# A change to a kernel

A Trainium2 kernel in raw Bass. Each change is traced through the code before it is run; then its result is given, and at the end why.

## The inputs

The reference program's inputs, by name, type and shape:

~~~text
x: float32 [16, 56, 128]
ctx_1024: float32 [16, 1500, 128]
L0_attn_Wqk_t: float32 [128, 128]
L0_attn_Wv_t: float32 [128, 128]
L0_attn_Wo_t: float32 [128, 128]
L0_attn_tau_t: float32 [16, 1, 1]
L0_attn_Wqk_c: float32 [128, 128]
L0_attn_Wv_c: float32 [128, 128]
L0_attn_Wo_c: float32 [128, 128]
L0_attn_tau_c: float32 [8, 1, 1]
L0_attn_ln1_w: float32 [128]
L0_attn_ln1_b: float32 [128]
L0_attn_ln2_w: float32 [128]
L0_attn_ln2_b: float32 [128]
L0_attn_gamma1: float32 [128]
L0_attn_gamma2: float32 [128]
L0_xattn_wq: float32 [128, 128]
L0_xattn_bq: float32 [128]
L0_xattn_wk: float32 [128, 128]
L0_xattn_bk: float32 [128]
L0_xattn_wv: float32 [128, 128]
L0_xattn_bv: float32 [128]
L0_xattn_wo: float32 [128, 128]
L0_xattn_bo: float32 [128]
L0_ffn_gate_w: float32 [8, 128]
L0_ffn_wg: float32 [8, 512, 128]
L0_ffn_wu: float32 [8, 512, 128]
L0_ffn_wd: float32 [8, 128, 512]
~~~

## The kernel

This version passes the check below. Parts that the changes do not touch are left out, as marked.

~~~python
from contextlib import ExitStack
import numpy as np
import concourse.bass as bass
from concourse import mybir
F32 = mybir.dt.float32
F32R = mybir.dt.float32r
ALU = mybir.AluOpType
ACT = mybir.ActivationFunctionType
AX = mybir.AxisListType
B, N, D, S = 16, 56, 128, 1500
H, DH = 16, 8
CH, CD = 8, 16
E, I = 8, 512
EPS = 1e-5
PAIRS = B // 2
PITCH = 64
HQ = H * N
HALF = HQ // 2
KT, KR = 12, S // 12
# ... lines 20 to 23 left out
GH = 4
GROUPS = H // GH
SHIFT_ROW = 3 * GH * DH
BLOCK = 32
BLOCKS = D // BLOCK
OFF_BLOCK = 1e30
TILE = 256
# ... lines 31 to 40 stand in the diff
ROWS = ["gamma1", "gamma2", "bv", "bo"]
COLS = ["ln1_w", "ln1_b", "ln2_w", "ln2_b", "bq", "bk", "tau_t", "tau_c"]
class Steps:
    def __init__(self, engine, sem):
        self.engine, self.sem, self.n = engine, sem, 0
    def mark(self, instruction):
        instruction.then_inc(self.sem, 1)
        self.n += 1
    def wait(self):
        self.engine.wait_ge(self.sem, self.n)
# ... lines 51 to 53 left out
def shape_constants():
    row = np.arange(128)
    ident = np.eye(128)
    head = (row[:, None] // DH == np.arange(H)[None, :]) * 1.0
    den = (row[:, None] == 32 * (row[None, :] // 32) + 16) * 1.0
    quarter = (row[:, None] // DH % 4 == np.arange(4)[None, :]) * 1.0
    block = np.where(row[:, None] % BLOCK // CD == np.arange(BLOCK)[None, :] // CD, 0.0, OFF_BLOCK)
# ... lines 61 to 67 stand in the diff
    parts = {"ident": ident, "den": den, "block": block,
             "ones": np.ones((128, 128)), "head": head, "quarter": quarter, "before": before, "valid": valid, "lower": lower,
             "ids": ids, "pads": pads, "expert": expert}
    at, lots, n = {}, [], 0
    for name, a in parts.items():
        at[name] = (n, a.shape[1])
        lots.append(a.astype(np.float32))
        n += a.shape[1]
    return np.concatenate(lots, axis=1), at
def build(nc, x_in, ctx_in, mats_in, rows_in, cols_in, gate_in, consts_in, const_at, wgu_in, wd_in, slots_in, out):
    ctx = ExitStack()
    with ctx:
        def sb(name, shape, dt=F32):
            return ctx.enter_context(nc.sbuf_tensor(name, shape, dt))
        def sem(name):
# ... lines 83 to 88 stand in the diff
        cols = sb("cols", [128, len(COLS)])
        gate = sb("gate", [128, E])
        consts = sb("consts", [128, consts_in.shape[1]])
        MAT = {n: mats[:, k, :] for k, n in enumerate(MATS[S1_MATS:])}
        ROW = {n: rows[:, k, :] for k, n in enumerate(ROWS)}
        COL = {n: cols[:, k:k + 1] for k, n in enumerate(COLS)}
        C = {n: consts[:, a:a + w] for n, (a, w) in const_at.items()}
# ... lines 96 to 111 left out
        slots_cleared = sem("slots_cleared")
# ... lines 113 to 127 left out
        def take_moments(step, src):
            step.mark(take_stats(src, range(PAIRS)))
            step.wait()
            join_stats(range(PAIRS))
        def layernorm(dve, step, number, src, dst, ready):
            take_moments(step, src)
            dve.wait_ge(rstd_ready, number + 1)
            normed(dst, src, rstd, ready)
        def power(pool, number, dst, factor, added, pairs=slice(0, PAIRS)):
            nc.gpsimd.tensor_scalar(dst[:, pairs], moments[:, pairs, 1], factor, added, ALU.mult, ALU.add
                                    ).then_inc(eps_added, 1)
            pool.wait_ge(eps_added, number + 2)
            nc.gpsimd.tensor_tensor(dst[:, pairs], dst[:, pairs], minus_half[:, pairs], ALU.pow).then_inc(rstd_ready, 1)
        def layernorm_power(pool, number, pairs=slice(0, PAIRS)):
            pool.wait_ge(moments_ready, number)
# ... lines 143 to 152 left out
        def later(n, first):
            return not isinstance(n, int) or n >= first
# ... lines 155 to 158 left out
        max_turn = sb("max_turn", [128, 2, 128])
# ... lines 160 to 170 left out
        pv_done = sem("pv_done")
        cleared = sem("cleared")
        MISC = PS[:, 7, :]
# ... lines 174 to 177 left out
        def project_keys(pe, b, j, u, c, bank=MISC):
# ... lines 179 to 182 left out
        def project_values(pe, b, j, u, c, bank=MISC):
# ... lines 184 to 190 left out
        def read_keys(act, b, j, u, c, bank=MISC):
# ... lines 192 to 198 left out
            nc.scalar.activation(k_hi[:, j, k], bank[:, 0:KW], ACT.Identity, bias=COL["bk"]).then_inc(k_hi_ready, 1)
            nc.scalar.activation(k_full[:, k], bank[:, 0:KW], ACT.Identity, bias=COL["bk"]).then_inc(k_ready, 1)
# ... lines 201 to 208 left out
        def read_values(dve, b, j, c, bank=MISC):
            dve.wait_ge(v_projected, KC * b + c + 1)
            if c == 0 and later(b, 2):
                dve.wait_ge(pv_done, KT * (b - 1))
            nc.vector.tensor_tensor(
# ... lines 214 to 216 left out
                .broadcast_to([KR, 4, H // 2, 2 * DH]), ALU.add).then_inc(v_ready, 1)
# ... lines 218 to 222 left out
        with s1:
# ... lines 224 to 300 left out
            QUARTER_MASK = C["quarter"].unsqueeze(2).broadcast_to([128, GH, N])
            with nc.Block() as block:
                @block.sync
                def _(sp):
                    sp.dma_start(X[:, :, :], x_in).then_inc(x_loaded, 16)
# ... lines 306 to 310 left out
                    sp.dma_start(gate[:, :], gate_in).then_inc(weights_loaded, 16)
                    load_ctx(sp, 0, 0)
                    load_ctx(sp, 1, 1)
                    sp.dma_start(slots.rearrange("(p a) c -> p (a c)", p=128), slots_in.rearrange("(p a) c -> p (a c)", p=128)
                                 ).then_inc(slots_cleared, 16)
                @block.gpsimd
                def _(pool):
                    nc.gpsimd.memset(minus_half[:, :], -0.5).then_inc(eps_added, 1)
                    nc.gpsimd.memset(max_turn[:, :, :], 0.0)
# ... lines 320 to 325 left out
                    def blocks(p, j):
                        if later(p, 2):
                            pool.wait_ge(logits_done, p - 1)
                        if later(p, 2):
# ... lines 330 to 355 left out
                    nc.gpsimd.memset(gram_left[PITCH // 2:PITCH, :, :], 0.0).then_inc(left_filled, 1)
# ... lines 357 to 451 left out
                def _(dve):
# ... lines 453 to 494 left out
                    def normalise(p, j):
                        dve.wait_ge(exp_ready, p + 1)
                        tile = by_head(probs[:, p % PROBS, :])
                        nc.vector.tensor_reduce(out=row_sum[:, j, :], in_=tile, axis=AX.X, op=ALU.add).then_inc(sum_done, 1)
# ... lines 499 to 515 left out
                    for p in range(PAIRS):
# ... lines 517 to 522 left out
                        if p + 2 == PAIRS:
# ... lines 524 to 527 left out
                            step.wait()
                            join_stats(range(FRONT_PAIRS))
                    def norm_tokens(number, pairs):
                        dve.wait_ge(rstd_ready, number + 1)
# ... lines 532 to 542 left out
                    step.wait()
# ... lines 544 to 556 left out
                    def shift_gram(c):
# ... lines 558 to 562 left out
                        step.wait()
                        step.mark(nc.vector.tensor_reduce(out=least, in_=part, axis=AX.X, op=ALU.min))
                        step.wait()
                        nc.vector.tensor_tensor(part, part, least.unsqueeze(2).broadcast_to(half_of), ALU.subtract
                                                ).then_inc(gram_shift, 1)
                    def weights_of(c):
# ... lines 569 to 571 left out
                        step.wait()
                        step.mark(nc.vector.reciprocal(total, total))
                        step.wait()
# ... lines 575 to 591 left out
                    step.wait()
# ... lines 593 to 600 left out
                def _(pe):
                    def turn_tokens(number, c):
                        pe.wait_ge(y_ready, 2 * number + c + 1)
                        for p in range(4):
                            last = nc.tensor.transpose(PS[:, c, 128 * p:128 * p + 128], Y[:, 4 * c + p, :], C["ident"])
# ... lines 606 to 770 left out
        def load_expert(sp, e, j, gate_up, down):
            sp.dma_start(gate_up, wgu_in[bass.ds(e, 1), :, :].rearrange("a p n -> p (a n)")
                         ).then_inc(gate_up_loaded[j], 16)
            sp.dma_start(down, wd_in[bass.ds(e, 1), :, :, :].rearrange("a p t n -> p (a t) n")
# ... lines 775 to 778 left out
        with s2, s3:
# ... lines 780 to 786 stand in the diff
            HALF_ROWS = HALF_TILES[0].stop
# ... lines 788 to 799 left out
            def bank_turns():
                bank_of, uses = {}, 0
                for t in range(KT):
                    first, second, third = max_chunks(t)
                    before = [("max", n) for n in first]
                    for name, slots in (("key", KEY_SLOTS), ("value", VALUE_SLOTS), ("out", [OUT_SLOT]), ("turn", TURN_SLOTS)):
                        if t in slots:
                            before.append((name, slots.index(t)))
# ... lines 808 to 812 left out
            BANK_OF = bank_turns()
            def bank(name, n):
# ... lines 815 to 822 stand in the diff
            k_stack = sb2("k_stack", [SHIFT_ROW + 1, 2, GROUPS, S], F32R)
# ... lines 824 to 831 left out
            neg_rows = sb2("neg_rows", [HALF_ROWS, 2, 2, 128], F32R)
            heads_sum = sb2("heads_sum", [128, 4 * N])
            heads_inverse = sb2("heads_inverse", [128, 4 * N])
            heads_out2 = sb2("heads_out2", [128, 4, 2, PITCH])
            TILES, ROWS_RING = E + EXTRA, 4
            HP = PAIRS // 2
            s2.close()
            def sb3(name, shape, dt=F32):
                return s3.enter_context(nc.sbuf_tensor(name, shape, dt))
# ... lines 841 to 858 left out
            more_before = sb3("more_before", [128, E, E])
            begin = sb3("begin", [128, E])
            end = sb3("end", [128, E])
            base = sb3("base", [128, E])
            inside = sb3("inside", [128, EXTRA, E])
            below = sb3("below", [128, EXTRA, E])
            place = sb3("place", [128, EXTRA, E])
            number = sb3("number", [128, 2, EXTRA])
            table = sb3("table", [128, 2, EXTRA], U32)
            more_gate_up = sb3("more_gate_up", [128, 2 * I])
            more_down = sb3("more_down", [128, IT, D])
            tokens = sb3("tokens", [128, ROWS_RING, 2, WIDTH])
            tokensT = sb3("tokensT", [128, 2, TILE])
# ... lines 872 to 877 stand in the diff
            y3_ready = sem("y3_ready")
# ... lines 879 to 887 left out
            rows_doubled = sem("rows_doubled")
# ... lines 889 to 895 stand in the diff
            gate_done = sem("gate_done")
            gated_ready = sem("gated_ready")
            up_done = sem("up_done")
# ... lines 899 to 905 stand in the diff
            ROUTE_BANK, COUNT_BANK = FREE
            ROUTED = [slice(0, PAIRS - 1), slice(PAIRS - 1, PAIRS)]
# ... lines 908 to 925 left out
            max_turned = sem("max_turned")
            rows_ready = sem("rows_ready")
# ... lines 928 to 937 left out
            x2_ready = sem("x2_ready")
# ... lines 939 to 948 left out
            with nc.Block() as block:
                @block.sync
                def _(sp):
                    def load_stack(b, j):
                        if isinstance(b, int) and b < 2:
                            sp.wait_ge(k_lo_ready, KC * (b + 1))
                        else:
                            sp.wait_ge(s_done, KT * (b - 1))
# ... lines 957 to 966 left out
                    def load_shift(b, j, a):
                        sp.wait_ge(rows_ready, 2 * b + a + 1)
                        for r, t in enumerate(range(HALF_TILES[a].start, HALF_TILES[a].stop)):
                            sp.dma_start(q_stack[SHIFT_ROW:SHIFT_ROW + 1, j, 128 * t:128 * t + 128].bitcast(F32),
                                         neg_rows[r:r + 1, j, a, :].bitcast(F32)).then_inc(shift_loaded[j], 16)
# ... lines 972 to 975 left out
                    sp.dma_start(k_stack[SHIFT_ROW:SHIFT_ROW + 1, :, :, :].rearrange("p j g k -> p (j g) k").bitcast(F32),
                                 ones_row.unsqueeze(1).broadcast_to([1, 2 * GROUPS, S])).then_inc(ones_loaded, 16)
# ... lines 978 to 982 left out
                    load_copies(slice(2, B), copies_loaded)
                    def period(b, j, u):
# ... lines 985 to 992 left out
                        if isinstance(b, int) and b == B - 3:
                            sp.wait_ge(k_projected, KC * B)
# ... lines 995 to 1010 stand in the diff
                        sp.wait_ge(down_done, 2 * (n - 2))
                        load_expert(sp, e, n % 3, GATE_UP[n % 3], DOWN[n % 3])
                    sp.wait_ge(placed, 16 * 2 * PAIRS)
                    for n in range(ROWS_RING - 1):
# ... lines 1015 to 1017 left out
                        load_tokens(n, n * REGION)
# ... lines 1019 to 1027 stand in the diff
                    pool.wait_ge(rstd_ready, 5)
                    nc.gpsimd.memset(ones_row, 1.0).then_inc(ones_ready, 1)
                    pool.wait_ge(ones_ready, 1)
                    nc.gpsimd.memset(heads_out2[:, :, :, N:PITCH], 0.0).then_inc(pads_cleared, 1)
                    pool.wait_ge(pads_cleared, 1)
                    layernorm_power(pool, 5, slice(1, PAIRS))
# ... lines 1034 to 1045 left out
                    def stack_queries(b, j):
                        lay = [SHIFT_ROW, GROUPS, GH, N]
# ... lines 1048 to 1070 left out
                    nc.gpsimd.tensor_tensor(X[:, :, :], X[:, :, :], ROW["bo"].unsqueeze(1).broadcast_to([128, PAIRS, D]),
                                            ALU.add).then_inc(o_scaled, 1)
                    def period(b, j, u):
                        if exists(b + 1, B):
                            if later(b, 1):
                                pool.wait_ge(s_done, KT * b)
# ... lines 1077 to 1083 left out
                        if isinstance(b, int) and b == 0:
# ... lines 1085 to 1093 stand in the diff
                                    slot_rows[:, k, p, :], None).then_inc(placed, 16)
                    layernorm_power(pool, 6, slice(0, PAIRS - 1))
                    pool.wait_ge(y3_ready, 2)
                    pool.wait_ge(s_done, KT * (B - 1))
                    nc.gpsimd.tensor_copy(slot_rows[:, 1, 0:PAIRS - 1, 0:D], slot_rows[:, 0, 0:PAIRS - 1, 0:D]
# ... lines 1099 to 1119 stand in the diff
                        act.wait_ge(y2_turned, c + 1)
                        nc.scalar.copy(dst, src).then_inc(y2_copied, 1)
                    nc.scalar.copy(wk_hi[:, :], MAT["wk"]).then_inc(wk_split, 1)
                    read_keys(act, 1, 1, 0, 0, FIRST_KEY_BANKS[0])
                    copy_y2(0, T[:, 0:2 * PITCH], PS[:, 1, 0:2 * PITCH])
# ... lines 1125 to 1127 left out
                    for p in range(1, PAIRS):
                        last = nc.scalar.activation(Y2[:, p, :], X[:, p, :], ACT.Identity, bias=mean_shift[:, p:p + 1],
# ... lines 1130 to 1132 left out
                    for c, part in enumerate(REST):
                        copy_y2(c + 1, T[:, part], PS[:, 6:8, :].rearrange("p a n -> p (a n)")[:, part])
                    for c, part in enumerate(REST):
# ... lines 1136 to 1140 left out
                    def negate_rows(b, j, u, a):
                        if a == 0 and later(b, 2):
# ... lines 1143 to 1149 stand in the diff
                            act.wait_ge(pv_done, KT * b + t - RING + 1)
                        nc.scalar.activation(P[:, t % RING, :].rearrange("p (a n) -> p a n", a=2),
                                             PS[0:KR, 2 * (t % 2):2 * (t % 2) + 2, 0:HALF], ACT.Exp).then_inc(p_ready, 1)
                    def copy_sums(b):
                        act.wait_ge(pv_done, KT * (b + 1))
# ... lines 1155 to 1158 left out
                    def exp_weights(c):
                        act.wait_ge(route_shifted, c + 1)
                        own = weight[:, ROUTED[c], :]
                        nc.scalar.activation(own, own, ACT.Exp).then_inc(route_exp, 1)
                    def period(b, j, u):
                        for t in range(KT):
# ... lines 1165 to 1167 left out
                            if exists(b + 2, B) and t in KEY_SLOTS:
                                c = KEY_SLOTS.index(t)
                                read_keys(act, b + 2, j, u + 1, c, bank("key", c))
                            if exists(b + 1, B) and t in TURN_SLOTS:
                                negate_rows(b + 1, 1 - j, u if j == 0 else u + 1, TURN_SLOTS.index(t))
                            if t == SUMS_SLOT and later(b, 1):
# ... lines 1174 to 1179 left out
                        nc.scalar.activation(gated[:, n % 2, 2 * q:2 * q + 2, :], PS[:, q, :].rearrange("p (t n) -> p t n", t=2),
                                             ACT.Silu).then_inc(gated_ready, 1)
# ... lines 1182 to 1188 stand in the diff
                    copy_sums(B - 1)
                    act.wait_ge(y3_ready, 3)
                    nc.scalar.copy(slot_rows[:, 1, PAIRS - 1, 0:D], slot_rows[:, 0, PAIRS - 1, 0:D]).then_inc(rows_doubled, 1)
                    exp_weights(1)
                    nc.scalar.activation(gated[:, 1, 0, 0:1], C["ones"][:, 0:1], ACT.Silu)
                    for n in range(TILES):
# ... lines 1195 to 1198 left out
                    weigh_results(TILES - 1)
                @block.vector
                def _(dve):
                    step = steps_of["dve"].again(dve)
                    step.mark(take_stats(X, range(1)))
                    step.wait()
# ... lines 1205 to 1210 left out
                    step.wait()
                    join_stats(range(1, PAIRS))
                    first = slice(0, 2 * PITCH)
# ... lines 1214 to 1216 left out
                    step.wait()
                    step.mark(nc.vector.tensor_copy(q_hi[:, first], q_all[:, first]))
                    step.wait()
                    for a in range(2):
                        heads = slice(H // 2 * a, H // 2 * a + H // 2)
                        lay = [128, H // 2, N]
# ... lines 1223 to 1233 left out
                    def join_max(b, a):
                        tiles = HALF_TILES[a]
                        dve.wait_ge(max_taken, QT7 * KC * b + tiles.stop * KC)
                        if later(b, 1):
                            dve.wait_ge(max_turned, 2 * b)
                        nc.vector.tensor_reduce(out=max_turn[:, a, 0:tiles.stop - tiles.start], in_=chunk_max[:, tiles, :],
                                                axis=AX.X, op=ALU.max).then_inc(max_ready, 1)
# ... lines 1241 to 1258 left out
                    def residual(u):
                        dve.wait_ge(out_done, u + 1)
                        nc.vector.tensor_tensor(X[:, bass.ds(u, 1), :], X[:, bass.ds(u, 1), :],
                                                OUT2.unsqueeze(1), ALU.add).then_inc(x2_ready, 1)
                    def norm_stats(pairs):
                        step.mark(take_stats(X, pairs))
                        step.wait()
# ... lines 1266 to 1271 left out
                    def copy_turned(g):
                        pairs = NORM_GROUPS[g][1]
# ... lines 1274 to 1276 left out
                    def route(c):
                        pairs = ROUTED[c]
# ... lines 1279 to 1286 left out
                        step.wait()
# ... lines 1288 to 1293 left out
                        step.wait()
                        before = C["before"].rearrange("p (e f) -> p e f", e=E).unsqueeze(1).broadcast_to(all_pairs)
                        step.mark(nc.vector.tensor_tensor(tie, tie, before, ALU.mult))
                        step.wait()
                        step.mark(nc.vector.tensor_tensor(beat, beat, tie, ALU.add))
                        step.wait()
                        step.mark(nc.vector.tensor_reduce(out=rank[:, pairs, :], in_=beat, axis=AX.X, op=ALU.add))
                        step.wait()
                        last = nc.vector.tensor_scalar(either[:, pairs, :], rank[:, pairs, :], 2.0, C["valid"], ALU.is_lt, ALU.mult)
                        if c == 0:
                            step.mark(nc.vector.tensor_scalar(so_far[:, 0, :], C["expert"], REGION / 128, None, ALU.mult))
                            for p in range(1, PAIRS):
                                step.wait()
                                last = nc.vector.tensor_tensor(so_far[:, p, :], so_far[:, p - 1, :], either[:, p - 1, :], ALU.add)
                                step.mark(last) if p + 1 < PAIRS else last.then_inc(choice_ready, 1)
# ... lines 1309 to 1314 left out
                        step.wait()
# ... lines 1316 to 1319 left out
                        step.wait()
                        step.mark(nc.vector.tensor_reduce(out=share[:, :, pairs], in_=shares[:, :, pairs, :], axis=AX.X, op=ALU.add))
                        step.wait()
                        step.mark(nc.vector.tensor_tensor(share_sum[:, pairs], share[:, 0, pairs], share[:, 1, pairs], ALU.add))
                        step.wait()
                        step.mark(nc.vector.tensor_scalar(share_sum[:, pairs], share_sum[:, pairs], 1e-30, None, ALU.max))
                        step.wait()
                        step.mark(nc.vector.reciprocal(share_sum[:, pairs], share_sum[:, pairs]))
                        step.wait()
# ... lines 1329 to 1334 left out
                        step.wait()
# ... lines 1336 to 1338 left out
                        step.wait()
                        nc.vector.tensor_tensor(slot_index[:, :, pairs], spot[:, :, pairs],
                                                C["pads"].rearrange("p (k a) -> p k a", k=2)[:, :, pairs], ALU.add
                                                ).then_inc(slots_ready, 1)
                    def plan_extras():
                        region = C["expert"]
                        step.mark(nc.vector.scalar_tensor_tensor(count[:, :], region, -float(REGION), count[:, :], ALU.mult, ALU.add))
                        step.wait()
                        step.mark(nc.vector.tensor_scalar(more[:, :], count[:, :], float(TILE), None, ALU.is_gt))
                        for m in range(2, REGION // TILE):
                            step.wait()
                            step.mark(nc.vector.scalar_tensor_tensor(more[:, :], count[:, :], float(m * TILE), more[:, :],
                                                                     ALU.is_gt, ALU.add))
                        step.wait()
                        before = C["before"].rearrange("p (e f) -> p e f", e=E)
                        step.mark(nc.vector.tensor_tensor(more_before[:, :, :], before, more[:, :].unsqueeze(1).broadcast_to([128, E, E]),
                                                          ALU.mult))
                        step.wait()
                        step.mark(nc.vector.tensor_reduce(out=begin[:, :], in_=more_before[:, :, :], axis=AX.X, op=ALU.add))
                        step.wait()
                        nc.vector.tensor_tensor(end[:, :], begin[:, :], more[:, :], ALU.add)
                        step.mark(nc.vector.tensor_scalar(base[:, :], region, float(REGION), float(TILE - BLANK), ALU.mult, ALU.add))
                        step.wait()
                        step.mark(nc.vector.scalar_tensor_tensor(base[:, :], begin[:, :], -float(TILE), base[:, :], ALU.mult, ALU.add))
                        lay = [128, EXTRA, E]
                        turn = C["expert"][:, 0:EXTRA].unsqueeze(2).broadcast_to(lay)
# ... lines 1365 to 1387 stand in the diff
                    dve.wait_ge(wk_split, 1)
# ... lines 1389 to 1391 left out
                    def period(b, j, u):
                        for t in range(KT):
                            first, second, third = max_chunks(t)
                            mb, mj = max_batch(b, j, t)
                            if exists(mb, B):
                                take_chunks(mb, mj, first)
                            if exists(b + 1, B) and t in VALUE_SLOTS:
                                c = VALUE_SLOTS.index(t)
                                read_values(dve, b + 1, 1 - j, c, bank("value", c))
# ... lines 1401 to 1410 left out
                            if isinstance(b, int) and b == B - 2 and t == OUT_SLOT:
                                dve.wait_ge(x2_ready, PAIRS - 1)
# ... lines 1413 to 1423 left out
                    dve.wait_ge(x2_ready, PAIRS)
# ... lines 1425 to 1429 left out
                    def copy_tokens(n):
# ... lines 1431 to 1433 left out
                        nc.vector.tensor_copy(tokensT[:, n % 2, :], PS[:, 4 + n % 2, 0:TILE]).then_inc(tokens_copied, 1)
# ... lines 1435 to 1443 left out
                    for n in range(TILES):
                        if n + 1 < TILES:
                            copy_tokens(n + 1)
                        for q in range(2):
# ... lines 1448 to 1453 stand in the diff
                    def first_key(c):
# ... lines 1455 to 1458 left out
                    nc.tensor.transpose(PS[:, 1, 0:2 * PITCH], Y2[:, 0, :], C["ident"]).then_inc(y2_turned, 1)
                    pe.wait_ge(y2_copied, 1)
                    nc.tensor.matmul(PS[:, 0, 0:2 * PITCH], MAT["wq"], T[:, 0:2 * PITCH], start=True, stop=True
# ... lines 1462 to 1478 left out
                    def take_bank(index, released):
                        if index in last_use:
                            pe.wait_ge(*last_use[index])
                        last_use[index] = released
                    def max_scores(b, j, n):
                        if n == 0:
                            if later(b, 1):
# ... lines 1486 to 1490 left out
                        if later(b, 1):
                            take_bank(max_bank(b, n), (max_taken, QT7 * KC * b + n + 1))
# ... lines 1493 to 1496 left out
                                pe.wait_ge(max_taken, n - 3)
# ... lines 1498 to 1510 stand in the diff
                            pe.wait_ge(q_stacked, b + 1)
                            pe.wait_ge(shift_loaded[j], 16 * QT7 * (u + 1))
                        if later(b, 1) or t >= 2:
                            pe.wait_ge(p_ready, KT * b + t - 1)
                        if t == KT - 1 and exists(b + 2, B):
# ... lines 1516 to 1523 left out
                    def weigh(b, j, t):
                        pe.wait_ge(p_ready, KT * b + t + 1)
# ... lines 1526 to 1536 left out
                        last.then_inc(pv_done, 1)
# ... lines 1538 to 1545 left out
                    def project_out(u):
                        pe.wait_ge(o_scaled, 2 * u + 3)
                        take_bank(BANK_OF["out", 0], (x2_ready, u + 1))
# ... lines 1549 to 1552 left out
                    for n in range(QT7 * KC):
                        max_scores(0, 0, n)
                        if n == TURN_REST:
                            turn_rest()
# ... lines 1557 to 1564 stand in the diff
                    for n in range(AHEAD):
                        max_scores(1, 1, n)
                    pe.wait_ge(ones_loaded, 16)
                    pe.wait_ge(wk_split, 2)
                    def turn_group(g):
                        pe.wait_ge(y3_ready, g + 1)
                        take_bank(NORM_BANKS[g], (y3_copied, g + 1))
                        for i, p in enumerate(NORM_GROUPS[g][1]):
                            last = nc.tensor.transpose(PS[:, NORM_BANKS[g], 128 * i:128 * i + 128], slot_rows[:, 0, p, 0:D], C["ident"])
                        last.then_inc(y3_turned, 1)
                    def route_logits(c):
                        pe.wait_ge(y3_copied, (2, 3)[c])
                        take_bank(ROUTE_BANK, (logits_read, c + 1))
# ... lines 1578 to 1598 left out
                    def period(b, j, u):
# ... lines 1600 to 1602 left out
                        for t in range(KT):
                            first, second, third = max_chunks(t)
# ... lines 1605 to 1609 left out
                            if exists(b + 2, B) and t in KEY_SLOTS:
# ... lines 1611 to 1614 left out
                                k = slice(KW * c, KW * c + KW)
                                three_passes(bank("key", c)[:, 0:KW], wk_hi[:, :], wk_lo[:, :], ctx_hi[:, k], ctx_lo[:, k]
                                             ).then_inc(k_projected, 1)
                            if exists(b + 1, B) and t in VALUE_SLOTS:
                                c = VALUE_SLOTS.index(t)
                                take_bank(BANK_OF["value", c], (v_ready, KC * (b + 1) + c + 1))
                                project_values(pe, b + 1, 1 - j, u if j == 0 else u + 1, c, bank("value", c))
                            if later(b, 1):
                                if t == DEN_SLOT:
                                    denominators(b - 1)
# ... lines 1625 to 1631 stand in the diff
                            if t in WEIGH_SLOTS:
                                q = WEIGH_SLOTS.index(t) - 1
                                for w in range(QUAD):
                                    if q >= 0:
                                        weigh(b, j, QUAD * q + w)
                                    elif later(b, 1):
                                        weigh(b - 1, 1 - j, KT - QUAD + w)
# ... lines 1639 to 1651 left out
                    def turn_tokens(n):
                        r = n % ROWS_RING
                        pe.wait_ge(tokens_loaded[r], 16 * (n // ROWS_RING + 1))
# ... lines 1655 to 1657 left out
                            last = nc.tensor.transpose(PS[:, 4 + n % 2, 128 * a:128 * a + 128], tokens[:, r, a, 0:D], C["ident"])
# ... lines 1659 to 1689 left out
def lay_out(a):
# ... lines 1691 to 1695 left out
    wo_t = a["L0_xattn_wo"].T.reshape(2, 4, 2, DH, D)
    wo = np.zeros((2, 2, 4, 32, D), f)
# ... lines 1698 to 1700 left out
    wo = wo.reshape(4, 128, D)
    mats = [a["L0_attn_" + n] for n in MATS[:6]] + [a["L0_xattn_" + n].T for n in MATS[6:9]] + list(wo)
    mats = np.ascontiguousarray(np.stack(mats, axis=1))
    rows = np.stack([a["L0_attn_gamma1"], a["L0_attn_gamma2"], a["L0_xattn_bv"], a["L0_xattn_bo"]])
    rows = np.ascontiguousarray(np.broadcast_to(rows, (128, 4, D)))
    cols = np.stack([a["L0_attn_ln1_w"], a["L0_attn_ln1_b"], a["L0_attn_ln2_w"], a["L0_attn_ln2_b"],
                     a["L0_xattn_bq"], a["L0_xattn_bk"],
# ... lines 1708 to 1725 stand in the diff
    from concourse.bass_utils import run_bass_kernel_spmd
    nc = bacc.Bacc("TRN2", target_bir_lowering=False, num_devices=1)
    arrays = lay_out(inputs)
    program(nc, arrays)
    got = run_bass_kernel_spmd(nc, [arrays], core_ids=[0]).results[0]["out"]
    halves = [got[PITCH * e:PITCH * e + N] for e in range(2)]
    return np.ascontiguousarray(np.stack(halves, axis=0).transpose(2, 0, 1, 3)).reshape(B, N, D)
~~~

## The check

Each version is built for the chip and then run in the instruction-level simulator with its race detector on. The run must end, and the outputs must be finite and agree with the reference within bounds. A version can fail by a data race, a semaphore race, a deadlock, NaN or inf, wrong values, a read of memory that it has not written, or a refusal by the build. The simulator fills memory that was never written with NaN and refuses most reads of bytes that still belong to an earlier tile. The race detector takes semaphore waits and drains, with what follows from them, as order. Queue order serves between TensorE's matmuls and transposes, except in the row-tile case below; on another engine it does not order a compute instruction's write after an earlier compute instruction's read, whatever the distance. It also counts as data races, when nothing orders them, two engines on one PSUM bank and 32-partition quadrant, reads included; two matmuls from different row tiles of one tiling mode into one bank and quadrant; and two Pool instructions in which different Q7 cores both read or both write the same 16 partitions, the cores being counted from each operand's start partition. A wait on an engine's compute instruction covers its earlier compute instructions. Most reads of SBUF or PSUM bytes last written under another tensor's name are refused, padding included.

## Change 1, to the kernel above

~~~diff
--- before.py
+++ after.py
@@ -31,10 +31,9 @@
 EXTRA = (2 * B * N - 1) // TILE
 REGION = -(-B * N // TILE) * TILE
 BLANK = E * REGION
-DUMP = BLANK + TILE
+DUMP = BLANK + EXTRA * TILE
 SLOTS = DUMP + 2 * PAIRS * 2 * (PITCH - N)
 WIDTH = D + 2
-UNUSED = TILE // PAIRS - 2 * (PITCH - N)
 U32 = mybir.dt.uint32
 MATS = ["Wqk_t", "Wv_t", "Wo_t", "Wqk_c", "Wv_c", "Wo_c", "wq", "wk", "wv", "wo0", "wo1", "wo2", "wo3"]
 S1_MATS = 6
@@ -61,7 +60,7 @@
     before = np.broadcast_to((np.arange(E)[None, :] < np.arange(E)[:, None]) * 1.0, (128, E, E)).reshape(128, -1)
     valid = (row[:, None] % PITCH < N) * 1.0
     lower = (row[:, None] < row[None, :]) * 1.0
-    ids = row[:, None] * PAIRS + np.arange(PAIRS)[None, :]
+    ids = np.concatenate([128 * PAIRS * k + row[:, None] * PAIRS + np.arange(PAIRS)[None, :] for k in range(2)], axis=1)
     spare = np.where(row % PITCH < N, 0, DUMP + 2 * PAIRS * (row // PITCH * (PITCH - N) + row % PITCH - N))
     pads = np.where(valid > 0, 0, spare[:, None] + np.arange(2 * PAIRS)[None, :])
     expert = np.broadcast_to(np.arange(E)[None, :], (128, E))
@@ -83,6 +82,7 @@
             return ctx.enter_context(nc.semaphore(name))
         PS = ctx.enter_context(nc.psum_tensor("PS", [128, 8, 512], F32))
         slots = nc.dram_tensor("slots", (SLOTS, WIDTH), F32, kind="Internal").ap()
+        parts = nc.dram_tensor("parts", (2 * 128 * PAIRS + SLOTS, D), F32, kind="Internal").ap()
         X = sb("X", [128, PAIRS, D])
         mats = sb("mats", [128, len(MATS) - S1_MATS, D])
         rows = sb("rows", [128, len(ROWS), D])
@@ -780,7 +780,7 @@
             EARLY = 8
             MAX_PLACES = [(2, 0, 2), (0, 0, 0), (1, 2, 0), (1, 0, 0), (0, 1, 0), (1, 0, 1),
                           (1, 0, 0), (1, 0, 0), (1, 0, 0), (2, 1, 1), (0, 0, 1), (0, 1, 1)]
-            KEY_SLOTS, VALUE_SLOTS, TURN_SLOTS = [5, 6, 7], [1, 2, 4], [3, 8]
+            KEY_SLOTS, VALUE_SLOTS, TURN_SLOTS = [3, 5, 7], [1, 2, 4], [3, 8]
             SUMS_SLOT, DEN_SLOT, INVERT_SLOTS, SCALE_SLOT, OUT_SLOT = 1, 2, [3, 4], 4, 8
             RING, QUAD, WEIGH_SLOTS = 6, 4, [0, 5, 9]
             HALF_TILES = [slice(0, -(-HALF // 128)), slice(-(-HALF // 128), QT7)]
@@ -815,8 +815,10 @@
                 return PS[:, BANK_OF[name, n], :]
             def max_bank(b, n):
                 return BANK_OF["max", n] if later(b, 1) else 2 + n % 4
-            def turn_bank(b, a):
-                return bank("turn", a) if later(b, 1) else MISC
+            def turn_place(j, a):
+                return BANK_OF["out", 0] if a == 1 and j == 0 else BANK_OF["turn", a]
+            def turn_bank(b, j, a):
+                return PS[:, turn_place(j, a), :] if later(b, 1) else MISC
             q_all = sb2("q_all", [128, B * PITCH])
             Y2 = q_all[:, :].rearrange("p (a d) -> p a d", a=PAIRS)
             q_hi = sb2("q_hi", [128, B * PITCH], F32R)
@@ -872,6 +874,7 @@
             gated = sb3("gated", [128, 2, IT, TILE])
             hidden = sb3("hidden", [128, 2, IT, TILE])
             results = sb3("results", [128, 2, 2, D])
+            both_parts = sb3("both_parts", [128, 2, PAIRS, D])
             T3 = ctxT[:, 0, 0:PAIRS * 128]
             GATE_UP = [w_gate_up[:, 0, :], w_gate_up[:, 1, :], more_gate_up[:, :]]
             DOWN = [w_down[:, 0, :, :], w_down[:, 1, :, :], more_down[:, :, :]]
@@ -889,7 +892,9 @@
             slots_ready = sem("slots_ready")
             placed = sem("placed")
             table_ready = sem("table_ready")
-            x2_stored = sem("x2_stored")
+            stored = sem("stored")
+            summed = sem("summed")
+            parts_loaded = [sem("parts_loaded_0"), sem("parts_loaded_1")]
             tokens_loaded = [sem(f"tokens_loaded_{i}") for i in range(ROWS_RING)]
             tokens_turned = sem("tokens_turned")
             tokens_copied = sem("tokens_copied")
@@ -899,7 +904,7 @@
             hidden_ready = sem("hidden_ready")
             down_done = sem("down_done")
             results_ready = sem("results_ready")
-            added = sem("added")
+            moved = [sem(f"moved_{i}") for i in range(ROWS_RING)]
             NORM_GROUPS = [(0, range(0, HP)), (1, range(HP, PAIRS - 1)), (1, range(PAIRS - 1, PAIRS))]
             FREE = [index for index in TURNING_BANKS if index != BANK_OF["out", 0]]
             NORM_BANKS = [FREE[0], FREE[1], FREE[1]]
@@ -995,16 +1000,12 @@
                             for e in range(2):
                                 load_expert(sp, e, e, GATE_UP[e], DOWN[e])
                     pipelined(sp, period, B)
-                    sp.wait_ge(x2_ready, PAIRS - 1)
-                    sp.dma_start(out[0:128, 0:PAIRS - 1, :], X[:, 0:PAIRS - 1, :]).then_inc(x2_stored, 16)
                     sp.wait_ge(x2_ready, PAIRS)
-                    sp.dma_start(out[0:128, PAIRS - 1:, :], X[:, PAIRS - 1:, :]).then_inc(x2_stored, 16)
-                    sp.dma_start(out[128:, :, :], X[0:UNUSED, :, :]).then_inc(x2_stored, 16)
                     load_expert(sp, 2, 2, GATE_UP[2], DOWN[2])
                     def load_tokens(n, first):
                         r = n % ROWS_RING
                         if n >= ROWS_RING:
-                            sp.wait_ge(added, 32 * (n - ROWS_RING + 1))
+                            sp.wait_ge(moved[r], 32 * (n // ROWS_RING))
                         sp.dma_start(tokens[:, r, :, :], slots[bass.ds(first, TILE), :].rearrange("(a p) c -> p a c", p=128)
                                      ).then_inc(tokens_loaded[r], 16)
                     def load_weights(n, e):
@@ -1019,9 +1020,20 @@
                     sp.wait_ge(table_ready, 1)
                     for x in range(EXTRA):
                         e = sp.value_load(table[0:1, 0, x:x + 1], min_val=0, max_val=E - 1)
-                        first = sp.value_load(table[0:1, 1, x:x + 1], min_val=0, max_val=BLANK)
+                        first = sp.value_load(table[0:1, 1, x:x + 1], min_val=0, max_val=BLANK + x * TILE)
                         load_weights(E + x, e)
                         load_tokens(E + x, first)
+                    for r in range(ROWS_RING):
+                        sp.wait_ge(moved[r], 32 * len(range(r, TILES, ROWS_RING)))
+                    halves = [slice(0, HP), slice(HP, PAIRS)]
+                    by_rank = parts[0:2 * 128 * PAIRS, :].rearrange("(k p a) d -> p k a d", k=2, a=PAIRS)
+                    for h, pairs in enumerate(halves):
+                        for k in range(2):
+                            sp.dma_start(both_parts[:, k, pairs, :], by_rank[:, k, pairs, :]).then_inc(parts_loaded[h], 16)
+                    for h, pairs in enumerate(halves):
+                        sp.wait_ge(summed, h + 1)
+                        sp.dma_start(out[:, pairs, :], X[:, pairs, :]).then_inc(stored, 16)
+                    sp.wait_ge(stored, 16 * len(halves))
                 @block.gpsimd
                 def _(pool):
                     layernorm_power(pool, 4, slice(0, 1))
@@ -1085,9 +1097,8 @@
                             pool.wait_ge(copies_loaded, 16 * STACK_DMAS)
                     split_context(2, 0, 1)
                     pipelined(pool, period, B)
-                    def place_rows(c):
-                        pool.wait_ge(slots_ready, c + 1)
-                        for p in range(ROUTED[c].start, ROUTED[c].stop):
+                    def place_rows(c, pairs):
+                        for p in pairs:
                             for k in range(2):
                                 nc.gpsimd.indirect_dma_start(
                                     slots, bass.IndirectOffsetOnAxis(ap=slot_index[:, k, p:p + 1], axis=0),
@@ -1099,21 +1110,20 @@
                                           ).then_inc(rows_doubled, 1)
                     pool.wait_ge(rows_doubled, 1)
                     pool.wait_ge(slots_cleared, 16)
-                    place_rows(0)
+                    pool.wait_ge(pv_done, KT * B)
+                    pool.wait_ge(slots_ready, 1)
+                    place_rows(0, range(0, 3))
                     layernorm_power(pool, 7, slice(PAIRS - 1, PAIRS))
+                    place_rows(0, range(3, PAIRS - 1))
                     pool.wait_ge(rows_doubled, 2)
-                    place_rows(1)
-                    pool.wait_ge(x2_stored, 48)
-                    every_row = out.rearrange("p a d -> (p a) d")
+                    pool.wait_ge(slots_ready, 2)
+                    place_rows(1, range(PAIRS - 1, PAIRS))
                     for n in range(TILES):
                         pool.wait_ge(results_ready, 2 * (n + 1))
-                        if n >= 1:
-                            pool.wait_ge(added, 32 * n)
                         for a in range(2):
                             row = tokens[:, n % ROWS_RING, a, D + 1:D + 2].bitcast(U32)
-                            nc.gpsimd.indirect_dma_start(every_row, bass.IndirectOffsetOnAxis(ap=row, axis=0),
-                                                         results[:, n % 2, a, :], None, compute_op=ALU.add).then_inc(added, 16)
-                    pool.wait_ge(added, 32 * TILES)
+                            nc.gpsimd.indirect_dma_start(parts, bass.IndirectOffsetOnAxis(ap=row, axis=0),
+                                                         results[:, n % 2, a, :], None).then_inc(moved[n % ROWS_RING], 16)
                 @block.scalar
                 def _(act):
                     def copy_y2(c, dst, src):
@@ -1143,7 +1153,7 @@
                             act.wait_ge(shift_loaded[j], 16 * QT7 * u)
                         act.wait_ge(max_turned, 2 * b + a + 1)
                         r = slice(0, HALF_TILES[a].stop - HALF_TILES[a].start)
-                        nc.scalar.mul(neg_rows[r, j, a, :], turn_bank(b, a)[r, 0:128], -1.0).then_inc(rows_ready, 1)
+                        nc.scalar.mul(neg_rows[r, j, a, :], turn_bank(b, j, a)[r, 0:128], -1.0).then_inc(rows_ready, 1)
                     def exps(b, t):
                         act.wait_ge(s_done, KT * b + t + 1)
                         if later(b, 1) or t >= RING:
@@ -1182,7 +1192,7 @@
                     def weigh_results(n):
                         act.wait_ge(down_done, 2 * n + 2)
                         if n >= 2:
-                            act.wait_ge(added, 32 * (n - 1))
+                            act.wait_ge(moved[(n - 2) % ROWS_RING], 32 * ((n - 2) // ROWS_RING + 1))
                         for a in range(2):
                             nc.scalar.activation(results[:, n % 2, a, :], PS[:, 6 + n % 2, D * a:D * a + D], ACT.Copy,
                                                  scale=tokens[:, n % ROWS_RING, a, D:D + 1]).then_inc(results_ready, 1)
@@ -1365,23 +1375,24 @@
                         nc.vector.tensor_tensor(inside[:, :, :], turn, begin[:, :].unsqueeze(1).broadcast_to(lay), ALU.is_ge)
                         step.mark(nc.vector.tensor_tensor(below[:, :, :], turn, end[:, :].unsqueeze(1).broadcast_to(lay), ALU.is_lt))
                         step.wait()
-                        nc.vector.tensor_tensor(inside[:, :, :], inside[:, :, :], below[:, :, :], ALU.mult)
-                        step.mark(nc.vector.scalar_tensor_tensor(place[:, :, :], turn, float(TILE),
-                                                                 base[:, :].unsqueeze(1).broadcast_to(lay), ALU.mult, ALU.add))
+                        step.mark(nc.vector.tensor_tensor(inside[:, :, :], inside[:, :, :], below[:, :, :], ALU.mult))
                         step.wait()
                         nc.vector.tensor_tensor(below[:, :, :], inside[:, :, :], region.unsqueeze(1).broadcast_to(lay), ALU.mult)
-                        step.mark(nc.vector.tensor_tensor(place[:, :, :], place[:, :, :], inside[:, :, :], ALU.mult))
+                        step.mark(nc.vector.tensor_tensor(place[:, :, :], inside[:, :, :], base[:, :].unsqueeze(1).broadcast_to(lay), ALU.mult))
                         step.wait()
                         nc.vector.tensor_reduce(out=number[:, 0, :], in_=below[:, :, :], axis=AX.X, op=ALU.add)
                         step.mark(nc.vector.tensor_reduce(out=number[:, 1, :], in_=place[:, :, :], axis=AX.X, op=ALU.add))
                         step.wait()
                         nc.vector.tensor_scalar(table[:, 0, :], number[:, 0, :], 0.0, None, ALU.add)
+                        step.mark(nc.vector.scalar_tensor_tensor(number[:, 1, :], C["expert"][:, 0:EXTRA], float(TILE), number[:, 1, :],
+                                                                 ALU.mult, ALU.add))
+                        step.wait()
                         nc.vector.tensor_scalar(table[:, 1, :], number[:, 1, :], float(BLANK), None, ALU.add).then_inc(table_ready, 1)
                     def last_period(t):
                         if t == 1:
                             copy_turned(0)
                             copy_turned(1)
-                            ids = C["ids"].unsqueeze(1).broadcast_to([128, 2, PAIRS])
+                            ids = C["ids"].rearrange("p (k a) -> p k a", k=2)
                             nc.vector.tensor_copy(slot_rows[:, :, :, D + 1].bitcast(U32), ids)
                         if t == SCALE_SLOT:
                             route(0)
@@ -1448,6 +1459,15 @@
                             multiply(n, q)
                         if n == 1:
                             plan_extras()
+                    for h in range(2):
+                        dve.wait_ge(parts_loaded[h], 32)
+                        pairs = slice(HP * h, HP * h + HP)
+                        for k in range(2):
+                            last = nc.vector.tensor_tensor(X[:, pairs, :], X[:, pairs, :], both_parts[:, k, pairs, :], ALU.add)
+                            if k == 0:
+                                step.mark(last)
+                                step.wait()
+                        last.then_inc(summed, 1)
                 @block.tensor
                 def _(pe):
                     pe.wait_ge(v_ready, KC)
@@ -1498,13 +1518,13 @@
                         t, c = n // KC, n % KC
                         nc.tensor.matmul(PS[:, max_bank(b, n), 0:KW], q_block_hi[:, j, 128 * t:128 * t + 128],
                                          k_hi[:, j, KW * c:KW * c + KW], start=True, stop=True).then_inc(max_scored, 1)
-                    def turn_max(b, a):
+                    def turn_max(b, j, a):
                         pe.wait_ge(max_ready, 2 * b + a + 1)
                         if later(b, 1):
-                            take_bank(BANK_OF["turn", a], (rows_ready, 2 * b + a + 1))
+                            take_bank(turn_place(j, a), (rows_ready, 2 * b + a + 1))
                         elif a == 1:
                             pe.wait_ge(rows_ready, 1)
-                        nc.tensor.transpose(turn_bank(b, a)[:, 0:128], max_turn[:, a, :], C["ident"]).then_inc(max_turned, 1)
+                        nc.tensor.transpose(turn_bank(b, j, a)[:, 0:128], max_turn[:, a, :], C["ident"]).then_inc(max_turned, 1)
                     def scores(b, j, u, t):
                         if t == 0:
                             pe.wait_ge(stack_loaded[j], 16 * STACK_DMAS * (u + 1))
@@ -1557,8 +1577,8 @@
                         if n == PROJECT_REST:
                             project_rest()
                         if n == HALF_TILES[0].stop * KC + 5:
-                            turn_max(0, 0)
-                    turn_max(0, 1)
+                            turn_max(0, 0, 0)
+                    turn_max(0, 0, 1)
                     for index in TURNING_BANKS:
                         last_use[index] = (max_taken, QT7 * KC)
                     pe.wait_ge(rows_ready, 2)
@@ -1625,7 +1645,7 @@
                                 if t == OUT_SLOT and j == 0:
                                     project_out(u - 1)
                             if exists(b + 1, B) and t in TURN_SLOTS:
-                                turn_max(b + 1, TURN_SLOTS.index(t))
+                                turn_max(b + 1, 1 - j, TURN_SLOTS.index(t))
                             if exists(mb, B):
                                 for n in second:
                                     max_scores(mb, mj, n)
@@ -1708,18 +1728,14 @@
                      np.repeat(a["L0_attn_tau_t"].reshape(H), DH), np.repeat(a["L0_attn_tau_c"].reshape(CH), CD)], axis=1)
     wgu = np.concatenate([a["L0_ffn_wg"].transpose(0, 2, 1), a["L0_ffn_wu"].transpose(0, 2, 1)], axis=2)
     wd = a["L0_ffn_wd"].reshape(E, D, IT, 128).transpose(0, 3, 2, 1)
-    row = np.arange(128)
-    pad_rows = row[row % PITCH >= N]
-    pad_ids = (pad_rows[:, None] * PAIRS + np.arange(PAIRS)[None, :]).reshape(-1).astype(np.uint32)
     slots = np.zeros((SLOTS, WIDTH), f)
-    unused = np.concatenate([pad_ids, 128 * PAIRS + np.arange(TILE - len(pad_ids), dtype=np.uint32)])
-    slots[:, D + 1] = unused[np.arange(SLOTS) % TILE].view(f)
+    slots[:, D + 1] = (2 * 128 * PAIRS + np.arange(SLOTS)).astype(np.uint32).view(f)
     return {"slots_in": slots, "x_in": x, "ctx_in": np.ascontiguousarray(a["ctx_1024"].transpose(0, 2, 1)), "mats_in": mats, "rows_in": rows,
             "cols_in": np.ascontiguousarray(cols), "gate_in": np.ascontiguousarray(a["L0_ffn_gate_w"].T),
             "consts_in": shape_constants()[0], "wgu_in": np.ascontiguousarray(wgu), "wd_in": np.ascontiguousarray(wd)}
 def program(nc, arrays):
     args = {k: nc.dram_tensor(k, v.shape, mybir.dt.from_np(v.dtype), kind="ExternalInput").ap() for k, v in arrays.items()}
-    out = nc.dram_tensor("out", (128 + UNUSED, PAIRS, D), F32, kind="ExternalOutput").ap()
+    out = nc.dram_tensor("out", (128, PAIRS, D), F32, kind="ExternalOutput").ap()
     build(nc, const_at=shape_constants()[1], out=out, **args)
 def kernel(**inputs):
     import concourse.bacc as bacc
~~~

### Trace

1. Hunks in order.
 - Constants: `DUMP = BLANK + EXTRA * TILE`; `UNUSED` goes.
 - `ids`: 16 columns, one set per rank k.
 - New internal DRAM tensor `parts`, `(2 * 128 * PAIRS + SLOTS, D)`.
 - `KEY_SLOTS` [5, 6, 7] becomes [3, 5, 7].
 - `turn_place` puts turn a=1, j=0 in the "out" bank.
 - New SBUF `both_parts`, 8 KiB per partition.
 - `x2_stored` and `added` go; `stored`, `summed`, `parts_loaded`, `moved` come.
 - sync: early stores go; ring waits on `moved[r]`; a new bound for `first`; final load of `parts` and store of `out`.
 - gpsimd: `place_rows` split, a wait on `pv_done`, plain scatter into `parts` in place of an accumulate into `out`.
 - scalar: `turn_bank` takes j; `weigh_results` waits on `moved`.
 - vector: `plan_extras` rearranged, `ids` view, final sums into X.
 - tensor: `turn_max` takes j.
 - host: new slot ids; `out` is (128, PAIRS, D).

2. Sizes. EXTRA = 1791 // 256 = 6, REGION = 4 * 256 = 1024, BLANK = 8192, DUMP = 9728, SLOTS = 9728 + 256 = 9984. The split by 128 gives a = 78, so the clearing DMA divides. `parts` has 2048 + 9984 = 12032 rows. The largest scatter index is 2048 + 9983 = 12031, in bounds.

3. `plan_extras`. For an extra x of expert e, `base` is 1024e + 256 - 8192 - 256*begin. The mask keeps `base`, the reduction gives that one value, and the new `scalar_tensor_tensor` adds 256x. Adding BLANK gives 1024e + 256 + 256(x - begin). With no expert inside, the result is 8192 + 256x, which equals the new `max_val`; x = 5 ends at 9728 = DUMP. Does the in-place update of `number[:, 1, :]` race? It is marked, and `step.wait()` precedes the read into `table`. The write of `below` also follows a `step.wait()` after its read. All values are exact in fp32. This closes.

4. Can two scatters hit the same row? The slot default is 2048 + slot, unique per slot. Token ids are 1024k + 8*row + p, unique per (k, row, p). The six blank tiles are now separate, so unordered scatters write different rows. The DMA page of the Trainium skill says indices must be unique within one indirect DMA, and they are. The removed `added` wait guarded read-modify-writes of `out`; the new copies need none for that purpose.

5. `moved`. Each tile makes two DMAs of 16, so 32. Tile 4 reloads ring slot 0 after `moved[0] >= 32`; tile 12 after 96. Tile n=2 reuses `results[:, 0]` after `moved[0] >= 32`; n=13 waits on `moved[3] >= 96`, the count after tiles 3, 7 and 11. Could a later tile's increments fill the count? Tile 4's scatter needs `results_ready`, hence tile 4's tokens, hence `moved[0] >= 32`, so no. The final waits are 128, 128, 96, 96 for 14 tiles, which cover every scatter before `parts` is read.

6. Turn banks. In an even period `turn_max(b + 1, 1 - j, 1)` has j argument 1 and uses the "turn" bank. In an odd period the argument is 0 and it uses the "out" bank. `project_out(u - 1)` runs only under `j == 0`, so the two alternate. The turn's `take_bank` waits for the release left by the bank's last use. Can the next `project_out` overwrite before ScalarE reads? The scores of that next batch wait on `shift_loaded[j]`; those DMAs wait on `rows_ready, 2 * b + a + 1`, incremented by the reading `mul`. TensorE reaches slot 8 only after that. The scalar side passes the same 1 - j, so both sides name one bank. This closes even if a loop keeps an older `last_use`.

7. Key slot 3. TensorE issues key then turn at t=3, and ScalarE also reads key then negates. `BANK_OF` comes from the omitted body of `bank_turns`, and some guards of `read_keys` are left out. `take_bank` follows each bank's index; nothing printed shows a cycle.

8. Pool order. `pool.wait_ge(pv_done, KT * B)` now stands before placing. Do the last weighings need Pool's later work? `layernorm_power(pool, 7, ...)` serves only the last pair, whose residual follows the last attention output. `layernorm_power(pool, 6, ...)` and the first doubling come before the wait. `slots_ready` 1 comes from `route(0)`, with `rstd_ready` for the first seven pairs already served. No printed cycle results.

9. `both_parts` and X. After all `moved` waits, four DMAs fill `both_parts`, two per half, each half on its own semaphore; vector waits for 32 each. The k=0 sum is marked and waited before k=1 reads X. `summed` h + 1 precedes each store, and `stored` 32 ends it. The area reuse is ordered, since `moved` follows the last results. The SBUF total cannot be formed.

10. Who writes `parts[0:2048]` before `by_rank` reads it? The only writer in the diff is the Pool scatter, whose indices come from column D + 1 of loaded token tiles. A valid token is in two slots, with ids 8*row + p and 1024 + 8*row + p, and both slots are in tiles. So all valid rows are written once.

11. And the pad rows, where row % 64 is 56 to 63? Their slots are `spare`, from DUMP = 9728 up. Take row 56, p = 0, k = 0: id 448, placed at slot 9728. Tiles read at most 6 * 256 rows from 8192, ending at 9727, plus regions below 8192. Slot 9728 is never loaded, so id 448 never reaches the scatter. Could an unused slot carry 448? Host ids now start at 2048, whereas the removed `pad_ids` named just such rows. So no.

12. Is there another initialisation? `parts` is `kind="Internal"`, is not an input, and no hunk clears it; only `slots` is loaded from `slots_in`. The unwritten rows are 16 partitions * 8 * 2 = 256.

13. The load `both_parts[:, k, pairs, :], by_rank[:, k, pairs, :]` takes all 128 partitions, pads included. Memory never written holds NaN, so partitions 56 to 63 and 120 to 127 of `both_parts` receive NaN. The vector add then makes X NaN there, and `out[:, pairs, :]` stores it. The old form stored X and accumulated finite zero-weighted results. The host slices `got[PITCH * e:PITCH * e + N]`, which drops these rows; the returned array alone would be finite. The tensor `out` and the steps before it are not.

14. Weighing. Ring, bank and placement changes close as far as printed. The one fault is certain on every schedule: 256 rows of `parts` are read without a writer. It shows as NaN in the final adds and the pad rows of `out`, rather than as wrong tokens. It could escape only if just the sliced result is examined. The forecast is NaN on the way, with the read of unwritten rows as its cause.

Verdict before the run: it produces NaN or inf (chance of passing: 35 in 100).

### Result

The version produced NaN or inf.

~~~text
NonfiniteError: parts has 8192 nan elements, 12.5%
~~~

## Trying a fix

Steps 10 to 13 found it. The 8192 elements are 16 pad partitions by 4 pairs by 128 columns, 12.5% of one `by_rank` load of 65536. The 256 pad rows of `parts` need finite data; zeros from `slots_in` supply it.

~~~diff
--- before.py
+++ after.py
@@ -1002,4 +1002,6 @@
                     pipelined(sp, period, B)
                     sp.wait_ge(x2_ready, PAIRS)
+                    sp.dma_start(parts[0:2 * 128 * PAIRS, :].rearrange("(g q) d -> g q d", g=4)[:, N * PAIRS:PITCH * PAIRS, :],
+                                 slots_in[0:4 * (PITCH - N) * PAIRS, 0:D].rearrange("(g q) d -> g q d", g=4)).then_inc(stored, 16)
                     load_expert(sp, 2, 2, GATE_UP[2], DOWN[2])
                     def load_tokens(n, first):
@@ -1012,4 +1014,5 @@
                         sp.wait_ge(down_done, 2 * (n - 2))
                         load_expert(sp, e, n % 3, GATE_UP[n % 3], DOWN[n % 3])
+                    sp.wait_ge(stored, 16)
                     sp.wait_ge(placed, 16 * 2 * PAIRS)
                     for n in range(ROWS_RING - 1):
@@ -1034,5 +1037,5 @@
                         sp.wait_ge(summed, h + 1)
                         sp.dma_start(out[:, pairs, :], X[:, pairs, :]).then_inc(stored, 16)
-                    sp.wait_ge(stored, 16 * len(halves))
+                    sp.wait_ge(stored, 16 * (1 + len(halves)))
                 @block.gpsimd
                 def _(pool):
~~~

Each of four groups of 512 rows ends in 64 pad rows, so the new DMA clears exactly 256. Its wait precedes the token loads, hence the scatters and the reads of `parts`. The final count becomes 48. Pad rows of X then gain only zeros. The remaining risk is a race or bank fault elsewhere in this large change that the NaN stop hid. Chance of passing: 82 in 100.

The patched version passed the check.

The run confirms that defined pad rows of `parts` suffice for the simulator; the patched version was not run on a chip. The patch cures the fault and keeps the change's scatter. `sp.wait_ge(stored, 16)` also orders the scatters after the clear, though their rows are disjoint; no run tested that placement alone. By the printed code, a wait before the `by_rank` loads would do, as would loading and adding only partitions 0 to 55 and 64 to 119; neither was run.

## Why change 1 failed

The rule is the checker's: memory never written is NaN, and a load of it is refused. Before the change, stores of X filled all row positions of `out` before anything was accumulated.

On a chip only pad partitions would hold leftovers. The Trainium skill's VectorE page makes each partition lane independent, and `got[PITCH * e:PITCH * e + N]` drops those rows, so only the checker objects (not run).

The trace in hindsight. Steps 10 to 12 decided it: one writer, pad slots beyond every tile, no initialisation.

Step 14 is false in "It shows as NaN in the final adds and the pad rows of `out`": the message names `parts`, and its count fits the source of one load, before any add. Step 13 has the same slip in "of `both_parts` receive NaN" and in "The vector add then makes X NaN there, and `out[:, pairs, :]` stores it", and step 14 again in "It could escape only if just the sliced result is examined": the run stopped with an error on `parts`, whatever part of the result is examined later. Step 2 overstates "The largest scatter index is 2048 + 9983 = 12031": that is the largest id on the host, while tiles end at slot 9727, so the scatter reaches at most 11775, also in bounds.

Step 7 rests on left-out lines of `bank_turns` and `read_keys`. The patched version keeps the key slots, turn places, placing order and `moved` waits, so those doubts close for the simulator only.

To carry over. When an accumulate into an initialised output becomes a scatter into a fresh internal tensor that is then loaded whole, list which rows the scatter indices can never name, padding included, and find who writes them before the load.
